# A change to a kernel

A Trainium2 kernel in raw Bass. Each change is traced through the code before it is run; then its result is given, and at the end why.

## The inputs

From the reference program:

~~~python
kernel_name = 'mk_pixart_seq_d2_seqx_r4_36a305'
~~~

The reference program's inputs, by name, type and shape:

~~~text
x: float32 [8, 256, 256]
cond_1024: float32 [8, 256]
ctx_768: float32 [8, 120, 192]
L0_xcond_ln1_w: float32 [256]
L0_xcond_ln1_b: float32 [256]
L0_xcond_g1_w: float32 [256, 256]
L0_xcond_g1_b: float32 [256]
L0_xcond_b1_w: float32 [256, 256]
L0_xcond_b1_b: float32 [256]
L0_xcond_ln2_w: float32 [256]
L0_xcond_ln2_b: float32 [256]
L0_xcond_g2_w: float32 [256, 256]
L0_xcond_g2_b: float32 [256]
L0_xcond_b2_w: float32 [256, 256]
L0_xcond_b2_b: float32 [256]
L0_xcond_sa_wq: float32 [256, 1024]
L0_xcond_sa_wkv: float32 [256, 2048]
L0_xcond_sa_wo: float32 [1024, 256]
L0_xcond_sa_bo: float32 [256]
L0_xcond_ca_lnc_w: float32 [192]
L0_xcond_ca_lnc_b: float32 [192]
L0_xcond_ca_wq: float32 [256, 1024]
L0_xcond_ca_wkv: float32 [192, 2048]
L0_xcond_ca_wo: float32 [1024, 256]
L0_xcond_ca_bo: float32 [256]
L0_xcond_ff_w1: float32 [256, 1024]
L0_xcond_ff_b1: float32 [1024]
L0_xcond_ff_w2: float32 [1024, 256]
L0_xcond_ff_b2: float32 [256]
L1_xcond_W_ada: float32 [256, 1536]
L1_xcond_b_ada: float32 [1536]
L1_xcond_W_qkv: float32 [256, 768]
L1_xcond_b_qkv: float32 [768]
L1_xcond_W_proj: float32 [256, 256]
L1_xcond_b_proj: float32 [256]
L1_xcond_W_ctx: float32 [192, 256]
L1_xcond_b_ctx: float32 [256]
L1_xcond_W_q: float32 [256, 256]
L1_xcond_W_k: float32 [256, 256]
L1_xcond_W_v: float32 [256, 256]
L1_xcond_W_out: float32 [256, 256]
L1_xcond_b_out: float32 [256]
L1_xcond_W_fc1: float32 [256, 1024]
L1_xcond_b_fc1: float32 [1024]
L1_xcond_W_fc2: float32 [1024, 256]
L1_xcond_b_fc2: float32 [256]
~~~

## The kernel

This version passes the check below. Parts that the changes do not touch are left out, as marked.

~~~python
from contextlib import ExitStack
import numpy as np
import concourse.bass as bass
from concourse import mybir
F32 = mybir.dt.float32
F16 = mybir.dt.float16
ALU = mybir.AluOpType
ACT = mybir.ActivationFunctionType
AX_X = mybir.AxisListType.X
P = 128
NB, N, D = 8, 256, 256
KD = D // P
TT = N // P
H = 16
NC, DC = 120, 192
TURNS = NB // 2
HI, LO = 0, 1
PARTS = ((HI, HI), (HI, LO), (LO, HI))
W_SCALE = 64.0
P_SCALE = 1024.0
AHEAD = 4
CHUNK = 1024
COLS = {}
def _columns():
    at = 0
    for name, c in (("ln1_w", 2), ("ln1_b", 2), ("ln2_w", 2), ("ln2_b", 2), ("g1_b", 2), ("b1_b", 2),
                    ("g2_b", 2), ("b2_b", 2), ("lnc_w", 2), ("lnc_b", 2), ("ff_b1", 8), ("b_ada", 12),
                    ("b_qk", 4), ("b_ctx", 2), ("b_fc1", 8)):
        COLS[name] = at
        at += c
    return at
NCOLS = _columns()
class Stage:
    def __init__(self, nc, ctx, index, name, kind, coef, eps, DH=0, cross=False, rope=False, gelu=None, order=0):
        self.index, self.name, self.kind, self.coef, self.eps = index, name, kind, coef, eps
        self.cross, self.rope, self.gelu, self.order = cross, rope, gelu, order
        self.att = kind == "att"
        def sem(what):
            return ctx.enter_context(nc.semaphore(f"{name}_{what}"))
        if self.att:
            self.DH = DH
            self.NK = NC if cross else N
            self.KP = NC if cross else P
            self.KT = self.NK // self.KP
            self.TH = P // DH
            self.M = H * DH // P
            self.HU = 4 if cross else 2
            self.HG = 256 // DH
            self.NG = H // self.HG
            self.UI = self.HG // self.HU
            self.U = self.NG * TT * self.UI
            self.NO = self.NG * TT
            self.NQK = self.M
            self.NV = (2 * self.KT) if DH == 64 else 1
            self.s_ready = sem("s_ready")
            self.max_ready = sem("max_ready")
            self.p_ready = sem("p_ready")
            self.pt_ready = sem("pt_ready")
            self.pt_hi = sem("pt_hi")
            self.pt_copied = sem("pt_copied")
            self.av_done = sem("av_done")
            self.rinv_ready = sem("rinv_ready")
            self.o_ready = sem("o_ready")
            self.oT_hi = sem("oT_hi")
            self.oT_done = sem("oT_done")
            self.v_hi = sem("v_hi")
            self.v_ready = sem("v_ready")
            self.vbias = DH == 16 and not cross
            if self.vbias:
                self.v_raw = sem("v_raw")
            self.qk_raw = sem("qk_raw")
            self.qk_out = sem("qk_out")
            if rope:
                self.rope_step = sem("rope_step")
            if cross:
                self.ctx_in = [sem(f"ctx_in{k}") for k in (0, 1)]
                self.chat_ready = sem("chat_ready")
                self.c_f32 = sem("c_f32")
                self.c_hi = sem("c_hi")
                self.cT_ready = sem("cT_ready")
                if rope:
                    self.ctx_stats = sem("ctx_stats")
                    self.ctx_sums = sem("ctx_sums")
                    self.ctx_veps = sem("ctx_veps")
                    self.ctx_rstd = sem("ctx_rstd")
                else:
                    self.c_raw = sem("c_raw")
        else:
            self.g_f32 = sem("g_f32")
            self.g_hi = sem("g_hi")
            self.g_ready = sem("g_ready")
    def norms(self):
        return [("next", w, 0) for w in ["LN"] + ["CN"] * self.cross + ["LX"] + ["CX"] * self.cross]
    def inputs(self):
        return [("next", w, j) for w, j in [("LNT", 0)] + [("CT", 0)] * self.cross
                + [("CP", 0)] * (self.cross and not self.rope)
                + ([("QK", j) for j in range(self.NQK)] if self.att else [])]
    def values(self):
        return [("next", "V", j) for j in range(self.NV)] if self.att else []
    def head(self, n):
        out = []
        if self.att:
            if 0 <= n - 2:
                out.append(("next", "T", n - 2))
            out += [("next", "S", n), ("next", "E", n)]
        return out
    def first_steps(self):
        out = [("next", "W", (self, c)) for c in range(self.chunks)] + self.norms() + self.inputs() + self.values()
        for n in range(AHEAD):
            out += self.head(n)
        return out
    def steps(self, nxt, heavy=None):
        split = [("own", "W", (heavy, c)) for c in range(heavy.chunks)] if heavy else []
        side = nxt.inputs() if nxt else []
        norms = nxt.norms() if nxt else []
        values = nxt.values() if nxt else []
        out = []
        if not self.att:
            half = len(norms) // 2
            out = norms[:half] + [("own", "F1", j) for j in range(2)] + norms[half:]
            out += [("own", "F1", j) for j in range(2, 4)] + side + values
            for n in range(AHEAD if nxt else 0):
                out += nxt.head(n)
            return out + [("own", "WO", 0)] + split
        due = []
        first_side = AHEAD + 2
        slots = max(1, self.U - first_side)
        for n in range(AHEAD, self.U + AHEAD):
            if n < self.U:
                out.append(("own", "S", n))
            if n - 2 < self.U:
                out.append(("own", "T", n - 2))
            if n < self.U:
                out.append(("own", "E", n))
            elif nxt:
                out += nxt.head(n - self.U)
            if n == AHEAD:
                out += norms[:len(norms) // 2]
            if n == AHEAD + 1:
                out += norms[len(norms) // 2:]
            if split and n > AHEAD:
                out.append(split.pop(0))
            if first_side <= n < self.U:
                k = n - first_side
                out += side[k * len(side) // slots:(k + 1) * len(side) // slots]
            if n >= self.U:
                k = n - self.U
                out += values[k * len(values) // AHEAD:(k + 1) * len(values) // AHEAD]
            while due and due[0][0] <= n:
                out.append(("own", "OT", due.pop(0)[1]))
            out.append(("own", "AV", n - 4))
            if (n - 4) % self.UI == self.UI - 1:
                due.append((n + 2, (n - 4) // self.UI))
        out += [("own", "OT", n) for _, n in due]
        return out + [("own", "WO", 0)] + split
JOBS = ("LNT", "CT", "CP", "QK", "V", "OT", "F1", "WO")
def count_jobs(steps):
    return sum(s[1] in JOBS for s in steps)
def build(nc, x_dram, ctx_dram, condT, cols, ropes, rows, weights, out):
    with ExitStack() as ctx:
        def sb(name, shape, dtype=F32):
            return ctx.enter_context(nc.sbuf_tensor(name, shape, dtype))
        def sem(name):
            return ctx.enter_context(nc.semaphore(name))
        stages = [
            Stage(nc, ctx, 0, "sa0", "att", 0, 1e-5, DH=64, rope=True, order=0),
            Stage(nc, ctx, 1, "ca0", "att", 0, 1e-5, DH=64, cross=True, rope=True, order=1),
            Stage(nc, ctx, 2, "ff0", "ffn", 1, 1e-5, gelu=ACT.Gelu),
            Stage(nc, ctx, 3, "sa1", "att", 2, 1e-6, DH=16, order=2),
            Stage(nc, ctx, 4, "ca1", "att", 3, 1e-6, DH=16, cross=True, order=3),
            Stage(nc, ctx, 5, "ff1", "ffn", 4, 1e-6, gelu=ACT.Gelu_apprx_tanh),
        ]
        xs = [x_dram] + [nc.dram_tensor(f"x_after_{st.name}", [NB, N, D], F32, kind="Internal").ap()
                       for st in stages[:-1]] + [out]
        coef_dram = nc.dram_tensor("coefs", [5, NB, P, 4], F32, kind="Internal").ap()
        WSIZE = 8192
        wsplit = [sb(f"wsplit{k}", [P, 2, WSIZE], F16) for k in (0, 1)]
        wload = [sb(f"wload{k}", [P, CHUNK]) for k in (0, 1)]
        chunks = []
        for st in stages:
            pieces = {}
            for src, k, n, at in weights[st.index].values():
                for kt in range(k):
                    col_, rows_ = at + kt * n, min(P, src.shape[0] - kt * P)
                    pieces.setdefault(col_ // CHUNK, []).append(
                        (col_ % CHUNK, rows_, n, src[kt * P:kt * P + rows_, :]))
            chunks.append([pieces[c] for c in sorted(pieces)])
            st.chunks = len(pieces)
        colsb = sb("colsb", [P, NCOLS])
        condsb = sb("condsb", [P, KD, NB])
        silub = sb("silub", [P, KD, NB])
        esb = sb("esb", [P, KD, NB])
        modsb = sb("modsb", [P, 20, NB])
        coefsb = sb("coefsb", [P, 5, NB, 4])
        ropesb = sb("ropesb", [P, 4, N])
        rowsb = sb("rowsb", [P, 7, D])
        ident = sb("ident", [P, P])
        headmask = sb("headmask", [P, 8])
        halfpow = sb("halfpow", [P, 2])
        epsb = sb("epsb", [P, 2, TT])
        tick = sb("tick", [P, 1])
        zero = sb("zero", [P, 1])
        bq4 = sb("bq4", [P, 2])
        xt = [sb(f"xt{k}", [P, TT, D]) for k in (0, 1)]
        xb = [sb(f"xb{k}", [P, TT, D]) for k in (0, 1)]
        yt = [sb(f"yt{k}", [P, TT, D]) for k in (0, 1)]
        coef = [sb(f"coef{k}", [P, 4]) for k in (0, 1)]
        ctxt = [sb(f"ctxt{k}", [P, DC]) for k in (0, 1)]
        chat = sb("chat", [P, DC])
        c32 = sb("c32", [P, 2, NC])
        cT = sb("cT", [P, 2, 2, NC], F16)
        cRaw = sb("cRaw", [P, 2, 2, NC], F16)
        stats = sb("stats", [P, TT, 6])
        mv = sb("mv", [P, TT, 2])
        veps = sb("veps", [P, TT])
        rstd = sb("rstd", [P, TT])
        cstats = sb("cstats", [P, 6])
        cmv = sb("cmv", [P, 2])
        cveps = sb("cveps", [P, 1])
        crstd = sb("crstd", [P, 1])
        xhat = sb("xhat", [P, TT, D])
        h32 = sb("h32", [P, KD, N])
        hT = sb("hT", [P, 2, KD, N], F16)
        qT = [sb(f"qT{k}", [P, 8, N]) for k in (0, 1)]
        kbd = [sb(f"kbd{k}", [P, H, N]) for k in (0, 1)]
        ksb = sb("ksb", [P, 2, N])
        v32 = sb("v32", [P, TT, D])
        vaug = [sb(f"vaug{k}", [P, 2, 2 * H * 65], F16) for k in (0, 1)]
        sh = [sb(f"sh{k}", [P, 2 * N]) for k in (0, 1)]
        t1 = [sb(f"t1_{k}", [P, 2 * N]) for k in (0, 1)]
        negmax = [sb(f"negmax{k}", [P, 4]) for k in (0, 1)]
# ... lines 232 to 236 left out
        def bank(name):
            return ctx.enter_context(nc.psum_tensor(name, [P, 512], F32))
# ... lines 239 to 270 left out
        def wview(st, name):
            k, n, at = weights[st.index][name][1:4]
            return wsplit[st.index % 2][:, :, at:at + k * n].rearrange("p s (k n) -> p s k n", k=k)
        def vview(t):
            st = t.st
            return vaug[t.par][:, :, 0:st.KT * H * (st.DH + 1)].rearrange("p s (t h d) -> p s t h d", t=st.KT, h=H)
        def kview(t):
            flat = kbd[t.par][:, :, :].rearrange("p h n -> p (h n)")
            return flat[:, 0:H * t.st.NK].rearrange("p (h n) -> p h n", h=H)
        class Batch:
            def __init__(self, st, i, par):
                self.st, self.i, self.par = st, i, par
                self.B = 2 * i + par
                self.G = 2 * i + (par + NB * st.index)
                self.GP = i + TURNS * st.index
        class Jobs:
            def __init__(self, i, per_turn, at):
                self.i, self.per_turn, self.at = i, per_turn, at
            def slot(self):
                j, self.at = self.at, self.at + 1
                return j % 2, self.i * (self.per_turn // 2) + j // 2, self.i * self.per_turn + j + 1
        def chunks_before(st, c):
            return sum(len(x) for x in chunks[:st.index]) + c
        def loads_before(st, c):
            g = chunks_before(st, c)
            flat = [x for stage_chunks in chunks for x in stage_chunks]
            return sum(len(x) for x in flat[g % 2:g:2])
        def walk(eng, run, enter, begin=None):
            enter(stages[0])
# ... lines 300 to 302 left out
            for s, st in enumerate(stages):
# ... lines 304 to 310 left out
                i = TURNS - 1
                nxt = stages[s + 1] if s + 1 < len(stages) else None
                run(Batch(st, i, 0), Batch(st, i, 1), Jobs(0, 0, at), st.steps(st, nxt))
                at += per
# ... lines 315 to 320 left out
        def _(sp):
# ... lines 322 to 328 left out
            def load_x(t, b):
                st = t.st
                if not (st.index == 0 and b is t.par):
                    sp.wait_ge(xhat_ready, t.G - 1)
                    sp.wait_ge(xb_ready, t.G - 1)
# ... lines 334 to 343 left out
            def store_y(t, b):
                sp.wait_ge(y_ready, t.G + 1)
                sp.dma_start(xs[t.st.index + 1][b].rearrange("(t p) d -> p t d", p=P), yt[t.par][:, :, :])\
                    .then_inc(stored[t.par], 16)
# ... lines 348 to 354 left out
            for s, st in enumerate(stages):
                nxt = stages[s + 1] if s + 1 < len(stages) else None
                with sp.Fori(0, TURNS - 1) as i:
                    for par in (0, 1):
# ... lines 359 to 364 left out
            for par in (0, 1):
                sp.wait_ge(stored[par], 16 * TURNS * len(stages) + 1)
        @block.gpsimd
        def _(pool):
# ... lines 369 to 386 left out
            def blank(st, par):
                t = Batch(st, 0, par)
                g.memset(kbd[par][:, :, :], 0.0)
                for kt in range(st.KT):
                    g.memset(vview(t)[:, HI, kt, :, st.DH], 1.0)
                    last = g.memset(vview(t)[:, LO, kt, :, st.DH], 0.0)
                last.then_inc(kv_blank, 1)
                pool.wait_ge(kv_blank, 2 * st.order + par + 1)
            def enter(st):
                if st.att:
                    if st.index:
                        pool.wait_ge(y_ready, NB * st.index - 1)
                    else:
                        pool.wait_ge(mod_mm, 1)
                    blank(st, 0)
                    if st.index == 0:
                        blank(st, 1)
            def norm_rstd(t):
                pool.wait_ge(ln_sums, t.G + 1)
                g.tensor_tensor(veps[:, :], mv[:, :, 1], epsb[:, t.st.index // 3, :], ALU.add)\
                    .then_inc(ln_veps, 1)
                pool.wait_ge(ln_veps, t.G + 1)
                g.tensor_tensor(rstd[:, :], veps[:, :], halfpow[:, :], ALU.pow).then_inc(ln_rstd, 1)
                pool.wait_ge(x_in[t.par], 32 * (t.GP + 1))
                g.tensor_tensor(xb[t.par][:, :, :], xt[t.par][:, :, :],
                                rowsb[:, t.st.index, :].unsqueeze(1).to_broadcast([P, TT, D]), ALU.add)\
                    .then_inc(xb_ready, 1)
            def ctx_norm_rstd(t):
                st = t.st
                pool.wait_ge(st.ctx_sums, t.B + 1)
                g.tensor_tensor(cveps[0:NC, :], cmv[0:NC, 1:2], epsb[0:NC, 0, 0:1], ALU.add)\
                    .then_inc(st.ctx_veps, 1)
                pool.wait_ge(st.ctx_veps, t.B + 1)
                g.tensor_tensor(crstd[0:NC, :], cveps[0:NC, :], halfpow[0:NC, 0:1], ALU.pow)\
                    .then_inc(st.ctx_rstd, 1)
            def finish_qk(t, j):
# ... lines 423 to 444 left out
                elif j == 1:
# ... lines 446 to 451 left out
                    last.then_inc(st.qk_out, 1)
            def run(own, nxt, jobs, steps):
                for whose, what, j in steps:
                    if what == "LN":
                        norm_rstd(nxt)
                    elif what == "CN" and nxt.st.rope:
                        ctx_norm_rstd(nxt)
                    elif what == "QK":
                        finish_qk(nxt, j)
                    elif what == "F1":
                        pool.wait_ge(own.st.g_f32, own.B * 4 + j + 1)
                        g.tensor_tensor(oT[:, HI, 2 * j:2 * j + 2, :].rearrange("p m n -> p (m n)"),
                                        t1[j % 2][:, :], zero[:, :].to_broadcast([P, 2 * N]), ALU.add)\
                            .then_inc(own.st.g_hi, 1)
            def begin(st):
                if st.att and st.index:
                    pool.wait_ge(y_ready, NB * st.index)
                    blank(st, 1)
            walk(pool, run, enter, begin)
        @block.scalar
        def _(act):
            a = nc.scalar
            def load_chunk(st, c):
                for col_, rows_, n, src in chunks[st.index][c]:
                    act.dma_start(wload[chunks_before(st, c) % 2][0:rows_, col_:col_ + n], src)\
                        .then_inc(w_in[chunks_before(st, c) % 2], 16)
            def begin(st):
                if st.index + 1 < len(stages):
                    nxt = stages[st.index + 1]
                    act.wait_ge(w_ready, chunks_before(nxt, 0))
                    for c in range(2):
                        load_chunk(nxt, c)
# ... lines 484 to 491 left out
            def col(name, c, rows_=P):
                return colsb[0:rows_, COLS[name] + c:COLS[name] + c + 1]
            def run(own, nxt, jobs, steps):
                    for whose, what, j in steps:
                        t = own if whose == "own" else nxt
                        st, B = t.st, t.B
                        if what in JOBS:
# ... lines 499 to 501 left out
                        if what == "W":
                            ws, c = j
                            at = chunks_before(ws, c)
                            if 1 <= c < ws.chunks - 1:
                                act.wait_ge(w_ready, at)
                                load_chunk(ws, c + 1)
                            act.wait_ge(w_in[at % 2], 16 * (loads_before(ws, c) + len(chunks[ws.index][c])))
                            a.activation(wsplit[ws.index % 2][:, HI, c * CHUNK:(c + 1) * CHUNK],
                                         wload[at % 2][:, :], ACT.Copy, scale=W_SCALE).then_inc(w_hi, 1)
                        elif what == "LNT":
                            act.wait_ge(pj_ready, count)
                            act.wait_ge(x_in[t.par], 32 * (t.GP + 1))
                            c = coef[t.par]
                            a.activation(h32[:, 0, :], pv[:, 0, :], ACT.Identity, scale=c[:, 0:1], bias=c[:, 2:3])
                            a.activation(h32[:, 1, :], pv[:, 1, :], ACT.Identity, scale=c[:, 1:2], bias=c[:, 3:4])\
                                .then_inc(h_f32, 1)
                            act.wait_ge(h_f32, t.G + 1)
                            act.sem_inc(pj_free[k], 1)
                            a.activation(hT[:, HI], h32[:, :, :], ACT.Copy).then_inc(h_hi, 1)
                        elif what in ("CT", "CP"):
                            act.wait_ge(pj_ready, count)
                            per = 1 if st.rope else 2
                            nth = B * per + (what == "CP") + 1
                            rows_ = P if what == "CP" else DC - P
                            for m, r in ((0, P), (1, rows_)):
                                src = ps[0:r, m * NC:(m + 1) * NC]
                                if what == "CP":
                                    last = a.activation(c32[0:r, m, :], src, ACT.Identity, scale=1 / W_SCALE,
                                                        bias=col("b_ctx", m))
                                elif st.rope:
                                    last = a.activation(c32[0:r, m, :], src, ACT.Identity,
                                                        scale=col("lnc_w", m, r), bias=col("lnc_b", m, r))
                                else:
                                    last = a.activation(c32[0:r, m, :], src, ACT.Copy)
                            last.then_inc(st.c_f32, 1)
                            act.wait_ge(st.c_f32, nth)
                            act.sem_inc(pj_free[k], 1)
                            dst = cT if what == "CP" or st.rope else cRaw
                            a.activation(dst[:, HI, 0, :], c32[:, 0, :], ACT.Copy)
                            a.activation(dst[0:rows_, HI, 1, :], c32[0:rows_, 1, :], ACT.Copy).then_inc(st.c_hi, 1)
                        elif what == "QK" and not st.rope:
                            act.wait_ge(pj_ready, count)
                            for m in (0, 1):
                                if j == 0:
                                    last = a.activation(qT[t.par][:, m, :], pv[:, m, :], ACT.Identity, scale=0.25 / W_SCALE,
                                                        bias=0.0 if st.cross else bq4[:, m:m + 1])
                                else:
                                    if m == 0 and not (isinstance(B, int) and B == 0):
                                        act.wait_ge(st.qk_out, B)
                                    last = a.activation(ksb[:, m, 0:st.NK], ps[:, m * st.NK:(m + 1) * st.NK],
                                                        ACT.Identity, scale=1 / W_SCALE,
                                                        bias=0.0 if st.cross else col("b_qk", 2 + m))
                            last.then_inc(st.qk_raw, 1)
                            act.wait_ge(st.qk_raw, B * 2 + j + 1)
                            act.sem_inc(pj_free[k], 1)
                        elif what == "V":
                            if st.vbias:
                                act.wait_ge(st.v_raw, B + 1)
                                for tt in range(TT):
                                    last = a.activation(vview(t)[:, HI, tt, :, 0:16],
                                                        v32[:, tt, :].rearrange("p (h d) -> p h d", h=H), ACT.Copy)
                            else:
                                act.wait_ge(pj_ready, count)
                                tt, h0, nh = (j // 2, 8 * (j % 2), 8) if st.DH == 64 else (0, 0, H)
                                last = a.activation(vview(t)[0:st.KP, HI, tt, h0:h0 + nh, 0:st.DH],
                                                    ps[0:st.KP, 0:nh * st.DH].rearrange("p (h d) -> p h d", h=nh),
                                                    ACT.Copy, scale=1 / W_SCALE)
                            last.then_inc(st.v_hi, 1)
                        elif what == "E":
                            act.wait_ge(st.max_ready, B * st.U + j + 1)
                            if j >= 2:
                                act.wait_ge(st.pt_ready, B * st.U + j - 1)
                            for hh in range(st.HU):
                                c = slice(hh * st.NK, (hh + 1) * st.NK)
                                last = a.activation(prob[j % 2][:, c], ps_s[j % 2][:, c], ACT.Exp,
                                                    bias=negmax[j % 2][:, hh:hh + 1])
                            last.then_inc(st.p_ready, 1)
                        elif what == "T":
                            act.wait_ge(st.pt_ready, B * st.U + j + 1)
                            if j >= 4:
                                act.wait_ge(st.av_done, B * st.U + j - 3)
                            elif whose == "next" and own and own.st.att:
                                act.wait_ge(own.st.av_done, (own.B + 1) * own.st.U + j - 3)
                            a.activation(probT[j % 4][0:st.KP, HI, :], ps_t[j % 2][0:st.KP, :], ACT.Copy,
                                         scale=P_SCALE).then_inc(st.pt_hi, 1)
                        elif what == "OT":
                            act.wait_ge(pj_ready, count)
                            g_, tt = j // TT, j % TT
                            a.activation(oT[:, HI, 2 * g_:2 * g_ + 2, tt * P:tt * P + P],
                                         ps[:, 0:256].rearrange("p (f n) -> p f n", f=2), ACT.Copy)\
                                .then_inc(st.oT_hi, 1)
                        elif what == "F1":
                            act.wait_ge(pj_ready, count)
                            if j >= 2:
                                act.wait_ge(st.g_ready, B * 4 + j - 1)
                            name = "ff_b1" if st.index == 2 else "b_fc1"
                            for m in (0, 1):
                                last = a.activation(t1[j % 2][:, m * N:(m + 1) * N], pv[:, m, :], st.gelu,
                                                    scale=1 / W_SCALE, bias=col(name, 2 * j + m))
                            last.then_inc(st.g_f32, 1)
                            act.wait_ge(st.g_f32, B * 4 + j + 1)
                            act.sem_inc(pj_free[k], 1)
            walk(act, run, lambda st: None, begin)
        @block.vector
        def _(dve):
            v = nc.vector
            dve.wait_ge(silu_step, 2)
            v.tensor_scalar(esb[:, :, :], esb[:, :, :], 1.0, None, ALU.add).then_inc(mod_step, 1)
            dve.wait_ge(mod_step, 1)
            v.reciprocal(esb[:, :, :], esb[:, :, :]).then_inc(mod_step, 1)
            dve.wait_ge(mod_step, 2)
            v.tensor_tensor(silub[:, :, :], esb[:, :, :], condsb[:, :, :], ALU.mult).then_inc(mod_step, 1)
            dve.wait_ge(mod_mm, 1)
            bias_at = [COLS["g1_b"] + c for c in range(8)] + [COLS["b_ada"] + c for c in range(12)]
            gains = (0, 1, 4, 5, 10, 11, 14, 15, 18, 19)
            for c, at in enumerate(bias_at):
                last = v.tensor_scalar(modsb[:, c, :], ps_j[0][:, c * NB:(c + 1) * NB], colsb[:, at:at + 1],
                                       1.0 if c in gains else 0.0, ALU.add, ALU.add)
            last.then_inc(mod_step, 1)
            dve.wait_ge(mod_step, 4)
            for s in range(5):
                for k in range(KD):
                    if s < 2:
                        w = colsb[:, COLS[("ln1_w", "ln2_w")[s]] + k:COLS[("ln1_w", "ln2_w")[s]] + k + 1]
                        b_ = colsb[:, COLS[("ln1_b", "ln2_b")[s]] + k:COLS[("ln1_b", "ln2_b")[s]] + k + 1]
                        gain, shift = modsb[:, 4 * s + k, :], modsb[:, 4 * s + 2 + k, :]
                        v.tensor_scalar(coefsb[:, s, :, k], gain, w, None, ALU.mult)
                        last = v.scalar_tensor_tensor(coefsb[:, s, :, 2 + k], gain, b_, shift, ALU.mult, ALU.add)
                    else:
                        c = 8 + 4 * (s - 2)
                        v.tensor_copy(coefsb[:, s, :, k], modsb[:, c + 2 + k, :])
                        last = v.tensor_copy(coefsb[:, s, :, 2 + k], modsb[:, c + k, :])
            last.then_inc(coef_ready, 1)
            dve.wait_ge(param_in, 64)
            dve.wait_ge(ident_step, 6)
            def norm(t):
                xs_ = xt[t.par]
                dve.wait_ge(x_in[t.par], 32 * (t.GP + 1))
                for tt in range(TT):
                    last = v.bn_stats(stats[:, tt, :], xs_[:, tt, :])
                last.then_inc(ln_stats, 1)
                dve.wait_ge(ln_stats, t.G + 1)
                v.memset(tick[:, :], 0.0)
                for tt in range(TT):
                    last = v.bn_aggr(mv[:, tt, :], stats[:, tt, :])
                last.then_inc(ln_sums, 1)
            def normalise(t):
                xs_ = xt[t.par]
                dve.wait_ge(ln_rstd, t.G + 1)
                if not (isinstance(t.G, int) and t.G == 0):
                    dve.wait_ge(h_ready, t.G)
                for tt in range(TT):
                    last = v.tensor_scalar(xhat[:, tt, :], xs_[:, tt, :], mv[:, tt, 0:1],
                                           rstd[:, tt:tt + 1], ALU.subtract, ALU.mult)
                last.then_inc(xhat_ready, 1)
            def norm_ctx(t):
                st = t.st
                rows_ = ctxt[t.par][0:NC, :]
                dve.wait_ge(st.ctx_in[t.par], 16 * (t.i + 1))
                if st.rope:
                    v.bn_stats(cstats[0:NC, :], rows_).then_inc(st.ctx_stats, 1)
                    dve.wait_ge(st.ctx_stats, t.B + 1)
                    v.memset(tick[:, :], 0.0)
                    v.bn_aggr(cmv[0:NC, :], cstats[0:NC, :]).then_inc(st.ctx_sums, 1)
            def normalise_ctx(t):
                st = t.st
                rows_ = ctxt[t.par][0:NC, :]
                if st.rope:
                    dve.wait_ge(st.ctx_rstd, t.B + 1)
                    v.tensor_scalar(chat[0:NC, :], rows_, cmv[0:NC, 0:1], crstd[0:NC, 0:1],
                                    ALU.subtract, ALU.mult).then_inc(st.chat_ready, 1)
                else:
                    v.tensor_copy(chat[0:NC, :], rows_).then_inc(st.chat_ready, 1)
            def run(own, nxt, jobs, steps):
                    for whose, what, j in steps:
                        t = own if whose == "own" else nxt
                        st, B = t.st, t.B
                        if what in JOBS:
# ... lines 680 to 719 left out
                        elif what == "CX":
                            normalise_ctx(t)
                        elif what == "QK" and st.rope:
                            half = st.NQK // 2
                            isk = j >= half
# ... lines 725 to 764 left out
                        elif what == "T":
                            dve.wait_ge(st.pt_hi, B * st.U + j + 1)
                            dst = probT[j % 4][0:st.KP]
                            v.scalar_tensor_tensor(dst[:, LO], ps_t[j % 2][0:st.KP, :], P_SCALE, dst[:, HI],
                                                   ALU.mult, ALU.subtract).then_inc(st.pt_copied, 1)
                        elif what == "AV" and j % st.UI == st.UI - 1:
                            n = j // st.UI
                            dve.wait_ge(st.av_done, B * st.U + j + 1)
                            w = st.DH + 1
                            o = ps_o[n % 2][:, 0:st.HG * w].rearrange("p (h d) -> p h d", h=st.HG)
# ... lines 775 to 794 left out
        def _(pe):
            te = nc.tensor
            pe.wait_ge(param_in, 64)
            pe.wait_ge(mod_w_in, 16 * len(weights["mod"]))
            pe.wait_ge(mod_step, 3)
            tile = 0
# ... lines 801 to 813 left out
            def enter(st):
                if st.index:
                    pe.wait_ge(w_ready, chunks_before(st, st.chunks))
            def project(ps_out, lhsT, rhs, rows_):
                todo = [(k, r, a_, b_) for k, r in enumerate(rows_) for a_, b_ in PARTS]
                for n, (k, r, a_, b_) in enumerate(todo):
                    last = te.matmul(ps_out, lhsT(a_, k, r), rhs(b_, k, r), start=(n == 0),
                                     stop=(n == len(todo) - 1))
                return last
            def run(own, nxt, jobs, steps):
                    for whose, what, j in steps:
                        t = own if whose == "own" else nxt
                        st, B = t.st, t.B
                        if what in JOBS:
                            k_, before, _count = jobs.slot()
                            ps = ps_j[k_]
                            pv = ps[:, :].rearrange("p (m n) -> p m n", m=2)
                            pe.wait_ge(pj_free[k_], before + 1)
                        if what == "LNT" and st.index == 0 and own is None:
                            pe.wait_ge(w_ready, chunks_before(st, st.chunks))
                        if what == "LNT":
                            pe.wait_ge(xhat_ready, t.G + 1)
                            for f in range(KD):
                                for tt in range(TT):
                                    last = te.transpose(pv[:, f, tt * P:(tt + 1) * P],
                                                        xhat[:, tt, f * P:(f + 1) * P], ident[:, :])
                        elif what == "CT":
                            pe.wait_ge(st.chat_ready, B + 1)
                            te.transpose(ps[:, 0:NC], chat[0:NC, 0:P], ident[0:NC, 0:NC])
                            last = te.transpose(ps[0:64, NC:2 * NC], chat[0:NC, P:DC], ident[0:NC, 0:NC])
                        elif what == "CP":
                            pe.wait_ge(st.c_raw, B + 1)
                            w = wview(st, "wctx")
                            for m in (0, 1):
                                last = project(ps[:, m * NC:(m + 1) * NC],
                                               lambda s, k, r: w[0:r, s, k, m * P:(m + 1) * P],
                                               lambda s, k, r: cRaw[0:r, s, k, :], (P, DC - P))
                        elif what == "QK":
                            half = st.NQK // 2
                            isk = j >= half
                            if j == 0:
                                pe.wait_ge(h_ready, t.G + 1)
                            if j == half and st.cross:
                                pe.wait_ge(st.cT_ready, B + 1)
                            w = wview(st, "wk" if isk else "wq")
                            n = st.NK if isk else N
                            src = cT if isk and st.cross else hT
                            rows_ = (P, DC - P) if isk and st.cross and st.rope else (P, P)
                            for mm in (0, 1):
                                m = 2 * (j % half) + mm
                                last = project(ps[:, mm * n:(mm + 1) * n],
                                               lambda s, k, r: w[0:r, s, k, m * P:(m + 1) * P],
                                               lambda s, k, r: src[0:r, s, k, 0:n], rows_)
                        elif what == "V":
                            w = wview(st, "wv")
                            src = cT if st.cross else hT
                            rows_ = (P, DC - P) if st.cross and st.rope else (P, P)
                            if st.DH == 64:
                                tt, hf = j // 2, j % 2
                                last = project(ps[0:st.KP, :],
                                               lambda s, k, r: src[0:r, s, k, tt * P:tt * P + st.KP],
                                               lambda s, k, r: w[0:r, s, k, hf * 512:(hf + 1) * 512], rows_)
                            else:
                                for tt in range(st.KT):
                                    last = project(ps[0:st.KP, tt * 256:(tt + 1) * 256],
                                                   lambda s, k, r: src[0:r, s, k, tt * P:tt * P + st.KP],
                                                   lambda s, k, r: w[0:r, s, k, :], rows_)
                        elif what == "S":
                            if j == 0:
                                if st.rope:
                                    pe.wait_ge(st.qk_out, (B + 1) * st.NQK)
                                else:
                                    pe.wait_ge(st.qk_raw, (B + 1) * 2)
                                    pe.wait_ge(st.qk_out, B + 1)
                            if j >= 2:
                                pe.wait_ge(st.p_ready, B * st.U + j - 1)
                            grp, rest = j // (TT * st.UI), j % (TT * st.UI)
                            tt, h0 = rest // st.UI, grp * st.HG + (rest % st.UI) * st.HU
                            kv = kview(t)
                            step = min(st.HU, st.TH)
                            for h in range(h0, h0 + st.HU, step):
                                c = (h - h0) * st.NK
                                last = te.matmul(ps_s[j % 2][:, c:c + step * st.NK],
                                                 qT[t.par][:, h // st.TH, tt * P:(tt + 1) * P],
                                                 kv[:, h:h + step, :], start=True, stop=True)
                            last.then_inc(st.s_ready, 1)
                        elif what == "T":
                            pe.wait_ge(st.p_ready, B * st.U + j + 1)
                            if j >= 2:
                                pe.wait_ge(st.pt_copied, B * st.U + j - 1)
                            elif own and own.st.att:
                                pe.wait_ge(own.st.pt_copied, (own.B + 1) * own.st.U + j - 1)
                            for blk in range(4):
                                last = te.transpose(ps_t[j % 2][0:st.KP, blk * P:(blk + 1) * P],
                                                    prob[j % 2][:, blk * st.KP:(blk + 1) * st.KP], ident[:, :])
                            last.then_inc(st.pt_ready, 1)
                        elif what == "AV":
                            if j == 0:
                                pe.wait_ge(st.v_ready, (B + 1) * st.NV)
                                pe.wait_ge(kv_blank, 2 * st.order + t.par + 1)
                            pe.wait_ge(st.pt_copied, B * st.U + j + 1)
                            n = j // st.UI
                            if j % st.UI == 0:
                                if n >= 2:
                                    pe.wait_ge(st.o_ready, B * st.NO + n - 1)
                            grp, rest = j // (TT * st.UI), j % (TT * st.UI)
                            w = st.DH + 1
                            for hh in range(st.HU):
                                pos = (rest % st.UI) * st.HU + hh
                                for kt in range(st.KT):
                                    blk = hh * st.KT + kt
                                    for n_part, (pp, vp) in enumerate(PARTS):
                                        last = te.matmul(ps_o[n % 2][:, pos * w:(pos + 1) * w],
                                                         probT[j % 4][0:st.KP, pp, blk * P:(blk + 1) * P],
                                                         vview(t)[0:st.KP, vp, kt, grp * st.HG + pos, :],
                                                         start=(kt == 0 and n_part == 0),
                                                         stop=(kt == st.KT - 1 and n_part == 2))
                            last.then_inc(st.av_done, 1)
                        elif what == "OT":
                            pe.wait_ge(st.o_ready, B * st.NO + j + 1)
                            for f in (0, 1):
                                last = te.transpose(ps[:, f * P:(f + 1) * P], osb[j % 2][:, f * P:(f + 1) * P],
                                                    ident[:, :])
                        elif what == "F1":
                            if j == 0:
                                pe.wait_ge(h_ready, t.G + 1)
                            w = wview(st, "w1")
                            for mm in (0, 1):
                                m = 2 * j + mm
                                last = project(pv[:, mm, :], lambda s, k, r: w[:, s, k, m * P:(m + 1) * P],
                                               lambda s, k, r: hT[:, s, k, :], (P, P))
                        elif what == "WO":
                            w = wview(st, "wo")
                            if st.att:
                                pe.wait_ge(st.oT_done, (B + 1) * st.NO)
                                kt_n = st.M
                            else:
                                pe.wait_ge(st.g_ready, (B + 1) * 4)
                                kt_n = 8
                            for tt in range(TT):
                                last = project(pv[:, tt, :], lambda s, k, r: oT[:, s, k, tt * P:(tt + 1) * P],
                                               lambda s, k, r: w[:, s, k, :], (P,) * kt_n)
                        if what in JOBS:
                            last.then_inc(pj_ready, 1)
            walk(pe, run, enter)
def kernel(**inputs):
    import concourse.bacc as _bacc
    from concourse import mybir as _mybir
    from concourse.bass_utils import run_bass_kernel_spmd as _run
    nc = _bacc.Bacc("TRN2", target_bir_lowering=False, num_devices=1)
    arrays = {}
    def dram(name, a):
        a = np.ascontiguousarray(a)
        arrays[name] = a
        return nc.dram_tensor(name, a.shape, _mybir.dt.from_np(a.dtype), kind="ExternalInput").ap()
    L0, L1 = "L0_xcond_", "L1_xcond_"
    g = {k: np.asarray(v) for k, v in inputs.items()}
    def columns(v):
        v = np.concatenate([v, np.zeros((-len(v)) % P, v.dtype)])
        return v.reshape(-1, P).T
    qkv_b = g[L1 + "b_qkv"]
    order = [g[L0 + "ln1_w"], g[L0 + "ln1_b"], g[L0 + "ln2_w"], g[L0 + "ln2_b"], g[L0 + "g1_b"], g[L0 + "b1_b"],
             g[L0 + "g2_b"], g[L0 + "b2_b"], g[L0 + "ca_lnc_w"], g[L0 + "ca_lnc_b"], g[L0 + "ff_b1"],
             g[L1 + "b_ada"], qkv_b[0:2 * D], g[L1 + "b_ctx"], g[L1 + "b_fc1"]]
    cols = dram("in_cols", np.concatenate([columns(v) for v in order], axis=1))
    condT = dram("in_condT", g["cond_1024"].reshape(NB, KD, P).transpose(2, 1, 0))
    rows = dram("in_rows", np.stack([g[L0 + "sa_bo"], g[L0 + "ca_bo"], g[L0 + "ff_b2"], g[L1 + "b_proj"],
                                     g[L1 + "b_out"], g[L1 + "b_fc2"], qkv_b[2 * D:3 * D]]))
    f32 = np.float32
    inv = (f32(1.0) / np.power(f32(10000.0), np.arange(0, 64, 2, dtype=f32) / f32(64))).astype(f32)
    ang = (np.arange(N, dtype=f32)[:, None] * inv[None, :]).astype(f32)
# ... lines 985 to 989 left out
    def w(name):
        return dram("in_" + name, g[name])
    def place(*items):
        out, at = {}, 0
        for name, src, n in items:
            k = -(-src.shape[0] // P)
            out[name] = (src, k, n, at)
            at += k * n
        return out
# ... lines 999 to 1012 left out
    for name in ("g1_w", "b1_w", "g2_w", "b2_w", "W_ada"):
        src = w((L1 if name == "W_ada" else L0) + name)
        mod.append((name, KD, src.shape[1], at if name != "W_ada" else 0, src))
        at += KD * src.shape[1]
    weights["mod"] = mod
    x = dram("in_x", g["x"])
    context = dram("in_ctx", g["ctx_768"])
    out = nc.dram_tensor("out_0", [NB, N, D], _mybir.dt.float32, kind="ExternalOutput").ap()
# ... lines 1021 to 1024 left out
~~~

## The check

Each version is built for the chip and then run in the instruction-level simulator with its race detector on. The run must end, and the outputs must be finite and agree with the reference within bounds. A version can fail by a data race, a semaphore race, a deadlock, NaN or inf, wrong values, a read of memory that it has not written, or a refusal by the build. The simulator fills memory that was never written with NaN and refuses most reads of bytes that still belong to an earlier tile.

## Change 1, to the kernel above

~~~diff
--- before.py
+++ after.py
@@ -18,7 +18,7 @@
 PARTS = ((HI, HI), (HI, LO), (LO, HI))
 W_SCALE = 64.0
 P_SCALE = 1024.0
-AHEAD = 4
+AHEAD = 2
 CHUNK = 1024
 COLS = {}
 def _columns():
@@ -100,8 +100,6 @@
     def head(self, n):
         out = []
         if self.att:
-            if 0 <= n - 2:
-                out.append(("next", "T", n - 2))
             out += [("next", "S", n), ("next", "E", n)]
         return out
     def first_steps(self):
@@ -125,14 +123,14 @@
         due = []
         first_side = AHEAD + 2
         slots = max(1, self.U - first_side)
-        for n in range(AHEAD, self.U + AHEAD):
+        for n in range(AHEAD, self.U + 4):
             if n < self.U:
                 out.append(("own", "S", n))
             if n - 2 < self.U:
                 out.append(("own", "T", n - 2))
             if n < self.U:
                 out.append(("own", "E", n))
-            elif nxt:
+            elif nxt and n - self.U < AHEAD:
                 out += nxt.head(n - self.U)
             if n == AHEAD:
                 out += norms[:len(norms) // 2]
@@ -145,11 +143,12 @@
                 out += side[k * len(side) // slots:(k + 1) * len(side) // slots]
             if n >= self.U:
                 k = n - self.U
-                out += values[k * len(values) // AHEAD:(k + 1) * len(values) // AHEAD]
+                out += values[k * len(values) // 4:(k + 1) * len(values) // 4]
             while due and due[0][0] <= n:
                 out.append(("own", "OT", due.pop(0)[1]))
-            out.append(("own", "AV", n - 4))
-            if (n - 4) % self.UI == self.UI - 1:
+            if n >= 4:
+                out.append(("own", "AV", n - 4))
+            if n >= 4 and (n - 4) % self.UI == self.UI - 1:
                 due.append((n + 2, (n - 4) // self.UI))
         out += [("own", "OT", n) for _, n in due]
         return out + [("own", "WO", 0)] + split
@@ -580,8 +579,6 @@
                             act.wait_ge(st.pt_ready, B * st.U + j + 1)
                             if j >= 4:
                                 act.wait_ge(st.av_done, B * st.U + j - 3)
-                            elif whose == "next" and own and own.st.att:
-                                act.wait_ge(own.st.av_done, (own.B + 1) * own.st.U + j - 3)
                             a.activation(probT[j % 4][0:st.KP, HI, :], ps_t[j % 2][0:st.KP, :], ACT.Copy,
                                          scale=P_SCALE).then_inc(st.pt_hi, 1)
                         elif what == "OT":
@@ -901,8 +898,6 @@
                             pe.wait_ge(st.p_ready, B * st.U + j + 1)
                             if j >= 2:
                                 pe.wait_ge(st.pt_copied, B * st.U + j - 1)
-                            elif own and own.st.att:
-                                pe.wait_ge(own.st.pt_copied, (own.B + 1) * own.st.U + j - 1)
                             for blk in range(4):
                                 last = te.transpose(ps_t[j % 2][0:st.KP, blk * P:(blk + 1) * P],
                                                     prob[j % 2][:, blk * st.KP:(blk + 1) * st.KP], ident[:, :])
~~~

### Trace

1. The diff, hunk by hunk.
 - `AHEAD` 4 to 2: the units (S, E) of the next batch run early; touches `ps_s`, `prob`, `negmax`, step order.
 - `head` loses its T entry: `ps_t`, `probT`, `pt_ready`, `pt_hi`, `pt_copied`.
 - `steps`: loop `range(AHEAD, self.U + 4)`, `nxt.head` only while `n - self.U < AHEAD`.
 - `values` spread over 4; AV and `due` guarded by `n >= 4`. Through `AHEAD`, the norms move to n = 2, 3, side starts at n = 4, W starts at n = 3.
 - ACT T loses its `own.st.av_done` wait (WAR on `probT`).
 - PE T loses its `own.st.pt_copied` wait (WAR on `ps_t`).

2. Coverage of units. U is 16 for sa0 (NG 4, TT 2, UI 2), 8 for ca0 (4·2·1), 16 for sa1 (1·2·8), 8 for ca1 (1·2·4). With U = 8, n runs 2..11. Own S and E cover 2..7, and the heads cover 0 and 1 (n = 8, 9, or `first_steps`, or the ffn loop, all with range 2). T covers n-2 = 0..7 for n = 2..9. AV covers n-4 = 0..7 for n = 4..11. Each unit gets each step once, so `s_ready`, `p_ready`, `pt_ready`, `pt_copied` and `av_done` still gain U per batch and every `B * st.U + j + 1` holds.

3. Values: at n = 8..11, k = 0..3, slices `k*len//4`. For NV = 4 one each; for NV = 1 only k = 3 carries it. All are emitted. Leaving `AHEAD` here would have overrun, but the literal 4 matches the four trips. Side: slots = U-4 = 4 or 12, k from 0 to slots-1, slices end at `len(side)`. All jobs are emitted once, so the job count and slot parity used by `Jobs` are the same; `first_steps` heads contain no job.

4. Does PE T0 overwrite `ps_t[0]` while DVE still reads the previous batch's T(U-2)? T0 is now an own step at n = 2, after every step of the previous list. That list has AV(U-1), and PE there executes `pe.wait_ge(st.pt_copied, B * st.U + j + 1)` with j = U-1, meaning all U copies by DVE are finished. DVE's copy itself waits `pt_hi`, so the ACT reader is finished too. PE passed that wait before issuing T0 or T1. The removed wait is implied. If the previous stage is ffn, the attention batch before it satisfied the same wait earlier.

5. Does ACT overwrite `probT[0..3]` while PE's last AVs still read them? ACT T0 waits `st.pt_ready >= B*U+1`, raised by PE's T0 transpose. PE program order puts the previous AV(U-4)..AV(U-1) ahead of it. The Trainium skill's PSUM page says matmuls start and complete in program order, and a transpose is a matmul in transpose mode; so T0's increment follows the completion of those AV reads. T1, T2 and T3 wait later `pt_ready` values. DVE's LO write waits `pt_hi`, hence follows. Within a batch, j >= 4 keeps `av_done >= B*U+j-3`. Closed by `pt_ready`.

6. `prob` and E. Next E0 writes `prob[0]` with no `pt_ready` wait. At n = U the list puts own T(U-2) before `nxt.head(0)`, and ACT's T waits `pt_ready` of T(U-2), so PE's read of `prob[0]` is over; at n = U+1, T(U-1) covers `prob[1]`. E2 at n = 2 waits `pt_ready >= B*U+1`, which is T0; T0 precedes E2 in ACT's list and PE runs T0 in the same trip. No gap.

7. `ps_s` and `negmax`. Next S0 on PE comes after own T(U-2), which waited `p_ready` for E(U-2), the last reader of `ps_s[0]`. Own S2 now sits before T0 rather than after; its `p_ready >= B*U+1` is E0, issued in the head. DVE's max lines are left out, but a max of unit 2 needs `s_ready` of S2, itself behind E0, so the reuse of `negmax[0]` is covered on that path.

8. Could the order form a cycle at n = 2..4? PE: S2 (needs E0), T0 (needs E0), S3 (needs E1), T1 (needs E1 only, as j < 2), S4 (needs E2), T2 (needs E2 and copy 0), AV0 (needs copy 0, `v_ready` and `kv_blank`). ACT: T0 (needs PE T0), E2 (needs max 2 and PE T0), T1, E3. DVE: max 2, copy 0, in the list's order. E0 and E1 were issued in the previous list and need nothing from this one. Every need points to an earlier entry. `v_ready` comes from the values of the previous list. No cycle.

9. Norms at n = 2 and 3. LN on pool writes `xb[nxt.par]`, last read when y of the batch before own was formed. DVE's norm is still behind that WO step in DVE's list, and pool waits `ln_sums` from that norm. `normalise` waits `h_ready >= t.G`, from own's LNT in the prior list. `load_x` waits `xhat_ready` and `xb_ready` at t.G-1, produced in that prior list too; its remaining lines are left out, but nothing it prints waits on a later own step. Side at n = 4 still follows LX at n = 3.

10. Side earlier. `qT` and `kbd` are written in `nxt.par`, whose readers were S steps of the batch before own, all finished on PE before these projections. `hT` is written after `pj_ready` of LNT, which follows own's V and QK on PE. For the `kbd` blank, `normalise` waits `ln_rstd` from pool; how `walk` places enter and begin is partly unseen, but LX precedes QK as before.

11. W now starts at n = 3. ACT writes `wsplit[ws.index % 2]`, which an earlier stage's WO may have read. ACT has already run E3 in that trip, and T1, which waits `pt_ready` of PE T1, issued after that WO. So the reads are finished. Loads stay paced by `w_ready` and `w_in`, counted by chunk, not by n. The turn receiving `heavy` is the one with `st.steps(st, nxt)`, at `i = TURNS - 1`.

12. `due`: first append when n-4 completes a unit group, with n >= 4; without the guard, n = 3 would give -1 % UI == UI-1, and the guard blocks it. OT order and `oT_done` counts match the earlier list.

13. Weighing. No fault followed from any printed line. The riskiest new access is ACT's write of `probT[0]` without `av_done`, closed by `act.wait_ge(st.pt_ready, B * st.U + j + 1)` behind PE's in-order AVs; `ps_t` is closed by AV's `pt_copied` wait. The remaining doubt lies in unseen DVE lines. The forecast is that the version passes.

Verdict before the run: it passes the check (chance of passing: 90 in 100).

### Result

The version passed the check.

## Why change 1 passed

A near version deadlocked:

~~~text
DeadlockException: Deadlock detected!
simulate(): machine quiescent with 17 timeline(s) still parked — deadlock:
  Core 0: PE waits for DVE, DVE waits for ACT, ACT waits for PE.
  The program has branches, so an instruction said to be still to come may never run.
  Core 0: PE is stuck at I-8276 (Matmult, kernel.py:906): sa0_pt_copied (Sem105) is 0 and must be >= 15. DVE I-4655 (TensorScalarPtr, kernel.py:767) would add 1, but DVE is stuck at it; 63 more instructions would add to it.
  Core 0: DVE is
~~~

From that version to this one:

~~~diff
--- before.py
+++ after.py
@@ -580,6 +580,4 @@
                             if j >= 4:
                                 act.wait_ge(st.av_done, B * st.U + j - 3)
-                            elif whose == "next" and own and own.st.att:
-                                act.wait_ge(own.st.av_done, (own.B + 1) * own.st.U + j - 3)
                             a.activation(probT[j % 4][0:st.KP, HI, :], ps_t[j % 2][0:st.KP, :], ACT.Copy,
                                          scale=P_SCALE).then_inc(st.pt_hi, 1)
@@ -901,6 +899,4 @@
                             if j >= 2:
                                 pe.wait_ge(st.pt_copied, B * st.U + j - 1)
-                            elif own and own.st.att:
-                                pe.wait_ge(own.st.pt_copied, (own.B + 1) * own.st.U + j - 1)
                             for blk in range(4):
                                 last = te.transpose(ps_t[j % 2][0:st.KP, blk * P:(blk + 1) * P],
~~~

The delicate place is PE's first transpose of a batch, T0, which overwrites `ps_t[0]` after its wait is gone. In the passing kernel before the change, T0 and T1 came from `head`, so `own` was the previous batch and `pe.wait_ge(own.st.pt_copied, (own.B + 1) * own.st.U + j - 1)` guarded reuse of `ps_t`. Once T leaves `head`, every T is an own step and `own` is the batch itself.

The near version kept that wait. For sa0, U is 16, so with B = 0 and j = 0 it demands 1·16 + 0 − 1 = 15 of the batch's own copies before its first transpose. The message prints that: `sa0_pt_copied` is 0 and must be >= 15. DVE's copy needs `pt_hi` from ACT, and ACT's needs `pt_ready` from PE, which is the cycle named.

Removing the wait is safe because PE's list for the attention batch before it holds AV(U-1), which executes `pe.wait_ge(st.pt_copied, B * st.U + j + 1)` with j = U-1. All copies out of both `ps_t` buffers are finished before PE reaches the next T0. The cycle is pinned by the message; the safety follows from the code and the simulator's pass. No chip run is shown.

The trace in hindsight. Step 4 decided it: AV(U-1)'s `pt_copied` wait implies the removed PE wait. Step 5 closes `probT` reuse through `pt_ready` and PE's in-order completion. The trace did not notice that the old PE wait, kept, would count the batch's own copies.

Step 3, "Leaving `AHEAD` here would have overrun", is false: with AHEAD = 2 and NV = 4 the slices are [0:2], [2:4], then empty, so each value is still emitted once.

Step 9, "produced in that prior list too", is false for t = nxt: a count of t.G-1 is reached by batch G-2, whose norm runs one list earlier, where own is G-3.

Steps 7, 9, 10 and 11 touch left-out lines. The pass settles the doubt about the unseen DVE lines for this simulated run.

To carry over. When a step moves from the previous batch's list to its own, re-evaluate each wait written with `own` using the first batch's numbers, since it may now count its own later work; before dropping it, find the earlier wait on the same engine that implies it.
